# A change to a kernel

A Trainium2 kernel in raw Bass. Each change is traced through the code before it is run; then its result is given, and at the end why.

## The inputs

From the reference program:

~~~python
kernel_name = 'mk_decoder_postln_d2_seqx_r8_83b1b7'
~~~

The reference program's inputs, by name, type and shape:

~~~text
x: float32 [8, 128, 512]
ctx_4096: float32 [8, 128, 512]
L0_attn_Wq: float32 [512, 512]
L0_attn_bq: float32 [512]
L0_attn_Wk: float32 [512, 512]
L0_attn_bk: float32 [512]
L0_attn_Wv: float32 [512, 512]
L0_attn_bv: float32 [512]
L0_attn_Wo: float32 [512, 512]
L0_attn_bo: float32 [512]
L0_ffn_base_W: float32 [512, 512]
L0_ffn_gate_W: float32 [28, 512]
L0_ffn_lora_A: float32 [28, 8, 512]
L0_ffn_lora_B: float32 [28, 512, 8]
L1_attn_Wqkv: float32 [1536, 512]
L1_attn_q_ln_w: float32 [512]
L1_attn_q_ln_b: float32 [512]
L1_attn_k_ln_w: float32 [512]
L1_attn_k_ln_b: float32 [512]
L1_attn_Wout: float32 [512, 512]
L1_xattn_Wq: float32 [1536, 512]
L1_xattn_Wk: float32 [384, 512]
L1_xattn_Wv: float32 [384, 512]
L1_xattn_Wo: float32 [512, 1536]
L1_ffn_A: float32 [8, 16, 512]
L1_ffn_B: float32 [8, 512, 16]
L1_ffn_Wr: float32 [8, 512]
L1_ffn_br: float32 [8]
~~~

## The kernel

This version passes the check below. Parts that the changes do not touch are left out, as marked.

~~~python
from contextlib import ExitStack
import numpy as np
import concourse.bass as bass
from concourse import mybir
F32 = mybir.dt.float32
F32R = mybir.dt.float32r
ALU = mybir.AluOpType
ACT = mybir.ActivationFunctionType
AX = mybir.AxisListType.X
P = 128
B, L, D = 8, 128, 512
KT = D // P
SLOTS = 2
TRIPS = B // SLOTS
LAYERS = 6
H, HD = 32, 16
HT = P // HD
PAD = 2 * HD
CH = 4
NCH = H // CH
XH, XKV, XD = 16, 4, 96
XG = XH // XKV
WIDE, NARROW = 64, 32
XT = 2 * L
TOPK = int(2 * np.log(L))
NE, ER = 28, 8
GH = NE // 2
LH, LR = 8, 16
# ... lines 29 to 34 stand in the diff
def shape_constants():
    t = np.arange(L)
    ck, sk = np.arange(L // 2 + 1), np.arange(1, L // 2)
    cos_e = lambda n, f: np.cos(2 * np.pi * np.outer(n, f) / L)
    sin_e = lambda n, f: np.sin(2 * np.pi * np.outer(n, f) / L)
    same = np.concatenate([cos_e(t, ck), sin_e(t, sk)], 1)
    swap = np.concatenate([sin_e(t, ck), cos_e(t, sk)], 1)
    weight = np.where((ck == 0) | (ck == L // 2), 1.0, 2.0)
    inv1 = np.concatenate([weight * cos_e(t, ck), 2 * cos_e(t, sk)], 1).T / L
    inv2 = np.concatenate([-weight * sin_e(t, ck), 2 * sin_e(t, sk)], 1).T / L
    ctx_even = same.copy()
    ctx_even[L - 1, 0] += L
    odd = np.arange(1, 2 * L, 2)[: L // 2]
    ang = lambda n: 2 * np.pi * np.outer(n, odd) / (2 * L)
    lag_odd = np.concatenate([np.cos(ang(t)), np.sin(ang(t))], 1)
    full = np.arange(2 * L)
    co, so = np.cos(ang(full)), np.sin(ang(full))
    hold = lambda m: np.concatenate([m[: L - 1], m[L - 1:].sum(0, keepdims=True)], 0)
    ctx_odd = np.concatenate([hold(co), hold(so)], 1)
    ctx_odd_swap = np.concatenate([hold(so), hold(co)], 1)
    oute1 = np.concatenate([weight * cos_e(t, ck), 2 * cos_e(t, sk)], 1).T / (2 * L)
    oute2 = np.concatenate([weight * sin_e(t, ck), -2 * sin_e(t, sk)], 1).T / (2 * L)
    outo1 = np.concatenate([2 * np.cos(ang(t)), 2 * np.cos(ang(t))], 1).T / (2 * L)
    outo2 = np.concatenate([2 * np.sin(ang(t)), -2 * np.sin(ang(t))], 1).T / (2 * L)
    tables = [same, ctx_even, swap, ctx_odd, ctx_odd_swap, lag_odd, inv1, inv2, oute1, oute2, outo1, outo2]
    dft = np.stack(tables, 1).astype(np.float32)
    slopes = (1.0 / np.power(2.0, np.arange(1, H + 1, dtype=np.float32) * (8.0 / H))).astype(np.float64)
# ... lines 62 to 71 stand in the diff
        "dft": dft, "masks": masks.astype(np.float32),
        "small": np.ascontiguousarray(small.astype(np.float32)),
    }, [float(s) for s in slopes]
def nth(trip, per_trip, j, before=0):
    return trip * per_trip + (j + before)
def decoder(nc, a, out, slopes):
    A0, AC, MOE, A1, XA, FF = range(LAYERS)
    NORMED_BY_ACT = (FF,)
    TURNED = {A0: 0, MOE: 1, A1: 2, XA: 3, FF: 4}
    es = ExitStack()
    with es:
        place = [ARENA]
        def sb(name, shape, dt=F32):
            at = place[0]
            place[0] += -(-4 * int(np.prod(shape[1:])) // 32) * 32
            assert place[0] <= ARENA_END, (name, place[0])
            return nc.alloc_sbuf_tensor_at(name, shape, dt, offset=at)
        def sem(name):
            return es.enter_context(nc.semaphore(name))
        def per_slot(name):
            return [sem(f"{name}{s}") for s in range(SLOTS)]
        both = range(SLOTS)
        NG = NE + NE * ER
        NX, NKV = XH * XD, XKV * XD
# ... lines 96 to 98 left out
        wr = sb("wr", [P, WORDS], F32R)
# ... lines 100 to 104 left out
        AT_Q0, AT_O0 = LOW, LOW + 3 * 2 * KT * D
        AT_GL = HIGH
        AT_BASE = AT_GL + 2 * KT * NG
        AT_LB = AT_BASE + 2 * KT * D
        AT_QKV1 = LOW
        AT_O1 = AT_QKV1 + 2 * KT * 3 * D
        AT_XQ = HIGH
        AT_XK = AT_XQ + 2 * KT * NX
        AT_AL = AT_XK + 2 * KT * NKV
        AT_XV = LOW
        AT_XO = AT_XV + 2 * KT * NKV
        AT_BL = AT_XO + 2 * NXO * D
        w_qkv0 = [region(AT_Q0 + i * 2 * KT * D, KT, D) for i in range(3)]
        w_o0 = region(AT_O0, KT, D)
        w_gl, w_base = region(AT_GL, KT, NG), region(AT_BASE, KT, D)
        w_lb = region(AT_LB, 2, D, GH * ER)
        w_qkv1, w_o1 = region(AT_QKV1, KT, 3 * D), region(AT_O1, KT, D)
        w_xq, w_xk = region(AT_XQ, KT, NX), region(AT_XK, KT, NKV)
        w_xv, w_xo = region(AT_XV, KT, NKV), region(AT_XO, NXO, D)
        w_al, w_bl = region(AT_AL, KT, NL), region(AT_BL, 1, D)
        raw = [sb(f"raw{i}", [P, max(PIECE, KT * NL)]) for i in range(2)]
        table = nc.alloc_sbuf_tensor_at("table", [P, 12 * P], F32, offset=ARENA + 4 * (HIGH + 8192))
        bo_row, bv_row = table[:, 0:D], table[:, D:2 * D]
        (DX, DC, DCS, DO, DOS, DL, I1, I2, E1, E2, O1, O2) = [table[:, i * P:(i + 1) * P] for i in range(12)]
# ... lines 129 to 139 stand in the diff
        tank = [sb(f"tank{s}", [P, TANK]) for s in both]
        st = [sb(f"stats{s}", [P, 160]) for s in both]
        def early(name, shape, at):
            return nc.alloc_sbuf_tensor_at(name, shape, F32, offset=ARENA + 4 * (HIGH + at))
        lag2 = [early(f"lag2_{s}", [P, KT, 8], 8192 + 12 * P + 32 * s) for s in both]
        gate2 = [early(f"gate2_{s}", [P, 8], 8192 + 12 * P + 64 + 8 * s) for s in both]
        gates = [early(f"gates{s}", [P, 3, NE + 8], 8192 + 12 * P + 80 + 112 * s) for s in both]
        hTh = sb("hTh", [P, KT, SLOTS, 2, P], F32R)
        hTl = sb("hTl", [P, KT, SLOTS, 2, P], F32R)
        xk_split = sb("xk_split", [XD, SLOTS, 2, XT], F32R)
        bank = [[es.enter_context(nc.psum_tensor(f"bank{s}_{i}", [P, 512], F32)) for i in range(4)] for s in both]
        def xb(trip, s):
            return x_all[:, trip * SLOTS + s, :]
        def view(s, at, n, parts=P):
            return tank[s][0:parts, at:at + n]
        qT = [view(s, 0, 512) for s in both]
        kT = [cin[s][:, :] for s in both]
        kM = [view(s, 512, 512) for s in both]
        pp = [[view(s, 1024 + 512 * i, 512) for i in range(2)] for s in both]
        pT = [[view(s, 2048 + 512 * i, 512) for i in range(2)] for s in both]
        vv = [view(s, 3072, H * PAD) for s in both]
        sums, hd = ([pp[s][i] for s in both] for i in range(2))
        def values_of(s, e):
            return vv[s].rearrange("p (h x) -> p h x", x=2 * PAD)[:, :, e * (PAD + HD):e * (PAD + HD) + HD]
        def every_other(ap, e):
            return ap.rearrange("p (h e d) -> p h e d", e=2, d=HD)[:, :, e, :]
# ... lines 166 to 213 left out
        kT_ready = per_slot("kT_ready")
        v_ready = per_slot("v_ready")
        kM_ready = per_slot("kM_ready")
        scores_psum = per_slot("scores_psum")
        max_ready = per_slot("max_ready")
# ... lines 219 to 266 left out
        PIECES_A0 = 2 * TRIPS
        PIECES_MOE = PIECES_A0 + 2
        PIECES_A1 = PIECES_MOE + 4 * TRIPS
        PIECES_XQ = PIECES_A1 + 4 * TRIPS
        PIECES_XV = PIECES_XQ + KT
        PIECES_XO = PIECES_XV + NXO
        PIECES_FF = PIECES_XO + 2
        BN, MV, RSTD, SHIFT = slice(0, 6), slice(6, 8), slice(8, 9), slice(9, 10)
        QKBN, QKMV, QKRSTD = slice(12, 24), slice(24, 28), slice(28, 30)
        NEGMAX, ROWMAX, ROWSUM = slice(32, 64), slice(64, 96), slice(96, 128)
        LAGNEG, LAGSUM = slice(128, 132), slice(132, 136)
        TOP2 = slice(136, 144)
        ONE_A, ONE_B, ONE_C = slice(144, 145), slice(145, 146), slice(146, 147)
        EIGHT = slice(148, 156)
        def seq(trip, y, j=1):
            return nth(trip, 1, j, y * TRIPS)
        def turned(trip, y, ahead=0):
            return nth(trip, 1, 1 + ahead, TURNED[y] * TRIPS)
        def normed(trip, y, j):
            per_trip = [2 if z in NORMED_BY_ACT else 1 for z in range(LAYERS)]
            return nth(trip, per_trip[y], j, TRIPS * sum(per_trip[:y]))
        def one_of(trip):
            return nth(trip, 1, 1)
        def heads_of(c):
            first = c * CH // HT * HT + c % (HT // CH)
            return range(first, first + HT - HT // CH + 1, HT // CH)
        def head_columns(at, c):
            h = heads_of(c)
# ... lines 295 to 300 stand in the diff
            return nth(trip, 1, 1, TRIPS if y == FF else 0)
        def f32(ap):
            return ap.bitcast(F32)
        def tiles(ap, k=KT):
            return ap.rearrange("p (k t) -> p k t", k=k)
        def raw_w0(i, e):
            return tiles(tank[i // 2][:, i % 2 * KT * D:(i % 2 + 1) * KT * D])[:, :, e * D // 2:(e + 1) * D // 2]
        def half_w0(i, lo, e):
            return (*w_qkv0, w_o0)[i][lo][:, :, e * D // 2:(e + 1) * D // 2]
        def tile_of(name, at, n, trip):
            count = -(-n // PIECE)
            w = n // count
            return [(a[name][:, bass.ds(trip, 1), j * w:(j + 1) * w].rearrange("p k n -> p (k n)"), w, P,
                     trip * n + (at + j * w), KT * n) for j in range(count)]
        def all_tiles(name, at, k, n, parts=P):
            return [(a[name][:, i, :], n, parts, at + i * n, k * n) for i in range(k)]
        def pieces_during_A0(trip):
            return tile_of("w_gl", AT_GL, NG, trip) + tile_of("w_base", AT_BASE, D, trip)
        def pieces_after_A0():
            return all_tiles("w_lb", AT_LB, 2, D, GH * ER)
        def pieces_during_AC(trip):
            return tile_of("w_qkv1", AT_QKV1, 3 * D, trip) + tile_of("w_o1", AT_O1, D, trip)
        def pieces_during_A1(trip):
            return tile_of("w_xq", AT_XQ, NX, trip) + tile_of("w_xk", AT_XK, NKV, trip)
        def pieces_from_A1():
            return (all_tiles("w_xv", AT_XV, KT, NKV) + all_tiles("w_xo", AT_XO, NXO, D)
                    + [(a["w_al"].rearrange("p k n -> p (k n)"), KT * NL, P, AT_AL, KT * NL)] + all_tiles("w_bl", AT_BL, 1, D))
# ... lines 328 to 334 left out
        def _(sp):
            def row(src, b):
                return src[bass.ds(b, 1)].rearrange("b p d -> (b p) d")
            def load_x(b):
                sp.dma_start(x_all[:, b, :], row(a["x"], b)).then_inc(x_loaded[b] if b < SLOTS else x_rest, 16)
            def fetch(pieces, trip, per_trip, before, which):
                for p, (src, n, parts, _, _) in list(enumerate(pieces))[which]:
                    sp.wait_ge(w_split, nth(trip, per_trip, FREE + p - 1, before))
                    sp.dma_start(raw[p % 2][0:parts, 0:n], src).then_inc(raw_loaded[p % 2], 16)
            def load_context(src, b, s):
                sp.dma_start(cin[s][:, :], row(src, b)).then_inc(c_loaded[s], 16)
            def context_used(y, trip, s):
                if y == AC:
                    sp.wait_ge(ctxf_psum[s], nth(trip, 4, 4))
                else:
                    sp.wait_ge(xqT_psum[s], nth(trip, XKV, XKV))
            def store(trip, s):
                sp.wait_ge(x_ready[s], seq(trip, FF))
                sp.dma_start(row(out, trip * SLOTS + s), xb(trip, s)).then_inc(stored[s], 16)
            for b in range(SLOTS):
                load_x(b)
            sp.dma_start(masks[:, :, :], a["masks"]).then_inc(ld_masks, 16)
            for i, n in enumerate("qkvo"):
                sp.dma_start(tank[i // 2][:, i % 2 * KT * D:(i % 2 + 1) * KT * D], a["w0_" + n]).then_inc(ld_w0[i], 16)
                if i == 0:
                    sp.dma_start(cols[:, :, :], a["cols"]).then_inc(ld_c, 16)
                    sp.dma_start(bo_row, a["bo"].partition_broadcast(P)).then_inc(ld_c, 16)
                    sp.dma_start(bv_row, a["bv"].partition_broadcast(P)).then_inc(ld_c, 16)
                    sp.dma_start(br_row[:, :], a["br"].partition_broadcast(P)).then_inc(ld_c, 16)
                    sp.dma_start(small[:, :], a["small"]).then_inc(ld_small, 16)
            for b in range(SLOTS, B):
                load_x(b)
            during = {A0: (pieces_during_A0, 2, 0), AC: (pieces_during_AC, 4, PIECES_MOE), A1: (pieces_during_A1, 4, PIECES_A1)}
            def fetch_during(y, t, which):
                if y in during:
                    pieces, per_trip, before = during[y]
                    fetch(pieces(t), t, per_trip, before, which)
            def keep_fed(y, t):
                last = t == TRIPS - 1
                if y in (AC, XA) and not last:
                    for s in both:
                        context_used(y, t, s)
                        load_context(a["ctx" if y == AC else "ctxT"], t * SLOTS + (SLOTS + s), s)
                fetch_during(y, t, slice(2, 4))
                if y == A0 and last:
                    sp.wait_ge(x_biased, SLOTS * TRIPS)
                    for s in both:
                        sp.wait_ge(v_ready[s], TRIPS)
                    sp.dma_start(table[:, :], a["dft"]).then_inc(ld_c, 16)
                if y == A1 and last:
# ... lines 385 to 391 stand in the diff
                if y == FF:
                    for s in both:
                        store(t, s)
                if y == A0 and last:
                    fetch(pieces_after_A0(), 0, 0, PIECES_A0, slice(0, 2))
                y1, t1 = (y + 1, 0) if last else (y, t + 1)
                if y1 < LAYERS:
                    fetch_during(y1, t1, slice(0, 2))
            fetch_during(A0, 0, slice(0, 2))
            for y in range(LAYERS):
                for t in range(TRIPS):
                    keep_fed(y, t)
            for s in both:
                sp.wait_ge(stored[s], 16 * TRIPS)
        @block.tensor
        def _(pe):
            mm = nc.tensor.matmul
            def mm3(dst, lhs, rhs, start, stop):
                mm(dst, lhs[1], rhs[0], start=start, stop=False)
                mm(dst, lhs[0], rhs[1], start=False, stop=False)
                return mm(dst, lhs[0], rhs[0], start=False, stop=stop)
            def pair(w, *at):
                return w[0][at], w[1][at]
            ALL = slice(None)
            def xT(s, k):
                return hTh[:, k, s, 1, :], hTl[:, k, s, 1, :]
            def x_to_features(trip, s, y, ahead, b):
                t, of = (0, y + 1) if trip + ahead == TRIPS else (trip + ahead, y)
                if of > A0:
# ... lines 421 to 428 left out
            def q_k_first(trip):
                for s in both:
                    pe.wait_ge(xT_ready[s], turned(trip, A0))
                for i in range(2):
                    for m in range(KT):
                        pe.wait_ge(w0_ready, 2 * i + m // 2 + 1)
                        dst = bank[i][m // 2][:, m % 2 * 256:(m % 2 + 1) * 256]
                        for k in range(KT):
                            ins = mm3(dst, pair(w_qkv0[i], ALL, k, slice(m * P, (m + 1) * P)),
                                      (hTh[:, k, :, 1, :], hTl[:, k, :, 1, :]), k == 0, k == KT - 1)
                        if m % 2:
                            ins.then_inc(qk0_psum, 1)
            def v_first(trip, s):
                pe.wait_ge(w0_ready, 6)
                for k in range(KT):
                    ins = mm3(bank[s][2][:, :], xT(s, k), pair(w_qkv0[2], ALL, k), k == 0, k == KT - 1)
                ins.then_inc(v0_psum[s], 1)
            def project_second(trip, s, i, tiles_of=range(KT)):
                if i == 0:
                    pe.wait_ge(xT_ready[s], turned(trip, A1))
                for k in tiles_of:
                    ins = mm3(bank[s][i][:, :], xT(s, k), pair(w_qkv1, ALL, k, slice(i * D, (i + 1) * D)), k == 0, k == KT - 1)
                if KT - 1 in tiles_of:
                    ins.then_inc(proj_psum[s], 1)
            def normed_to_features(trip, s):
                pe.wait_ge(qkn_ready[s], one_of(trip))
                for i in (1, 0):
# ... lines 456 to 470 stand in the diff
                    pe.wait_ge(v_ready[s], attn(trip, l))
                else:
                    pe.wait_ge(probsT_ready[s], chunk(trip, l, c))
                for j in range(CH):
                    ins = nc.tensor.transpose(bank[s][2][:, j * P:(j + 1) * P], pp[s][c % 2][:, j * P:(j + 1) * P], ident)
                ins.then_inc(probsT_psum[s], 1)
            def weigh_values(trip, s, l, c):
                pe.wait_ge(probsT_ready[s], chunk(trip, l, c + 1))
                m, e = c // 2, c % 2
                for j, h in enumerate(heads_of(c)):
                    ins = mm(bank[s][3][j * PAD:(j + 1) * PAD, m * P:(m + 1) * P], vv[s][:, h * PAD:(h + 1) * PAD],
                             pT[s][c % 2][:, j * P:(j + 1) * P], start=e == 0, stop=e == 1)
                ins.then_inc(pv_done[s], 1)
            def sums_to_features(trip, s, l):
                pe.wait_ge(sums_ready[s], nth(trip, 2, 2, 2 * l * TRIPS))
                for m in range(KT):
                    ins = nc.tensor.transpose(bank[s][0][:, m * P:(m + 1) * P], sums[s][:, m * P:(m + 1) * P], ident)
                ins.then_inc(sumsT_psum[s], 1)
            def attention_out(trip, s, l):
                pe.wait_ge(oT_ready[s], attn(trip, l))
                if l == 0:
                    pe.wait_ge(w0_ready, 8)
                w = (w_o0, w_o1)[l]
                for k in range(KT):
                    ins = mm3(bank[s][3][:, :], (hTh[:, k, s, 0, :], hTl[:, k, s, 0, :]), pair(w, ALL, k), k == 0, k == KT - 1)
                ins.then_inc(branch_psum[s], 1)
            def context_spectrum(trip, s, i, ahead=0):
# ... lines 498 to 503 left out
                mm(bank[s][(2, 0, 1, 3)[i]][:, :], (DC, DCS, DO, DOS)[i], cin[s][:, :], start=True, stop=True
                   ).then_inc(ctxf_psum[s], 1)
            def x_spectrum(trip, s):
                pe.wait_ge(x_ready[s], seq(trip, A0))
                pe.wait_ge(ln_var[s], TRIPS * AC)
                mm(bank[s][3][:, :], DX, xb(trip, s), start=True, stop=True).then_inc(xf_psum[s], 1)
            def correlation(trip, s):
                pe.wait_ge(cross_ready[s], one_of(trip))
                for m in range(KT):
                    mm(bank[s][2][:, m * P:(m + 1) * P], pr[s][0][:, m * P:(m + 1) * P], I1, start=True, stop=False)
                    ins = mm(bank[s][2][:, m * P:(m + 1) * P], pr[s][1][:, m * P:(m + 1) * P], I2, start=False, stop=True)
# ... lines 515 to 520 left out
            def lag_spectrum(trip, s):
                pe.wait_ge(lagwT_ready[s], one_of(trip))
                pe.wait_ge(ctxf_ready[s], nth(trip, 4, 4))
                mm(bank[s][3][:, :], DX, pr[s][1], start=True, stop=True).then_inc(lagf_psum[s], 1)
                mm(bank[s][0][:, :], DL, pr[s][1], start=True, stop=True).then_inc(lagf_psum[s], 1)
            def shifted_sum(trip, s):
                for i, (t, src) in enumerate(((E1, lagv[s]), (E2, lage[s]), (O1, pr[s][0]), (O2, pr[s][1]))):
                    if i % 2 == 0:
                        pe.wait_ge(shift_ready[s], nth(trip, 2, i // 2 + 1))
                    ins = mm(bank[s][1][:, :], t, src, start=i == 0, stop=i == 3)
# ... lines 531 to 552 left out
            def cross_keys(trip):
                for s in both:
                    pe.wait_ge(cT_ready[s], one_of(trip))
                for i in range(NKV // P):
                    for k in range(KT):
                        ins = mm3(bank[i % 2][i // 2][:, :], pair(w_xk, ALL, k, slice(i * P, (i + 1) * P)),
# ... lines 559 to 570 left out
            def cross_q(trip, s, g):
# ... lines 572 to 576 left out
                for k in range(KT):
                    ins = mm3(bank[s][2][:, 0:n], xT(s, k), pair(w_xq, ALL, k, slice(g * n, (g + 1) * n)), k == 0, k == KT - 1)
# ... lines 579 to 584 left out
            def cross_scores(trip, s, g):
# ... lines 586 to 590 left out
                for i in range(2):
                    for j in range(2):
                        ins = mm3(bank[s][i][:, j * XT:(j + 1) * XT], pair(xqT[s], ALL, 0, slice((2 * i + j) * P, (2 * i + j + 1) * P)),
# ... lines 594 to 602 left out
            def cross_values(trip, s, g):
# ... lines 604 to 606 left out
                for tile in range(XG * XD // P):
                    for t in range(2):
                        for _, row, j, first, n in [at for at in places if at[0] == tile]:
                            ins = mm(bank[s][0][row:row + n, tile * P:(tile + 1) * P],
                                     xv[s][:, t * NKV + g * XD + first:t * NKV + g * XD + first + n],
                                     xpT[s][:, (2 * j + t) * P:(2 * j + t + 1) * P], start=t == 0, stop=t == 1)
                ins.then_inc(xo_psum[s], 1)
            def cross_out(trip, s, g):
                pe.wait_ge(xo_ready[s], nth(trip, XKV, g + 1))
                pe.wait_ge(w_split, FREE + PIECES_XV + XG * XD // P * (g + 1))
                n = XG * XD // P
                for m in range(n):
                    ins = mm3(bank[s][3][:, :], (hTh[:, m, s, 0, :], hTl[:, m, s, 0, :]), pair(w_xo, ALL, g * n + m),
                              g == 0 and m == 0, g == XKV - 1 and m == n - 1)
                if g == XKV - 1:
                    ins.then_inc(branch_psum[s], 1)
            def routes_and_low(trip, s):
                pe.wait_ge(xT_ready[s], turned(trip, FF))
                for k in range(KT):
                    ins = mm3(bank[s][0][:, 0:NL], xT(s, k), pair(w_al, ALL, k), k == 0, k == KT - 1)
                ins.then_inc(mix_psum[s], 1)
            def low_to_rank(trip, s):
                pe.wait_ge(mixed_ready[s], mix(trip, FF))
                nc.tensor.transpose(bank[s][2][:, 0:P], low[s], ident).then_inc(mixedT_psum[s], 1)
            def heads_out(trip, s):
                pe.wait_ge(mixedT_ready[s], mix(trip, FF))
                mm3(bank[s][3][:, :], (hTh[:, 0, s, 0, :], hTl[:, 0, s, 0, :]), pair(w_bl, ALL, 0), True, True).then_inc(branch_psum[s], 1)
            def each(step, trip, *args):
                for s in both:
# ... lines 636 to 642 stand in the diff
                probs_transpose(trip, 0, l, NCH - 1)
                each(weigh_values, trip, l, NCH - 2)
                sums_to_features(trip, 0, l)
                probs_transpose(trip, 1, l, NCH - 1)
                weigh_values(trip, 0, l, NCH - 1)
                sums_to_features(trip, 1, l)
                weigh_values(trip, 1, l, NCH - 1)
                if next_x is not None:
                    each(x_to_features, trip, next_x, 1, 1)
                each(attention_out, trip, l)
            def first_layer(trip, more):
                q_k_first(trip)
                v_first(trip, 0)
                each(scores, trip, 0, 0)
                v_first(trip, 1)
                self_attention(trip, 0, A0 if more else None)
            def autocorrelation(trip, more):
                each(x_spectrum, trip)
                each(context_spectrum, trip, 1)
                each(correlation, trip)
                for s in both:
                    for i in (2, 3):
                        context_spectrum(trip, s, i)
                lag_weights_to_lags(trip, 0)
# ... lines 667 to 683 left out
            each(x_to_features, 0, A0, 0, 1)
# ... lines 685 to 700 left out
            for trip in range(TRIPS):
# ... lines 702 to 708 left out
                scores(trip, 0, 1, 0)
                project_second(trip, 1, 2, range(KT // 2, KT))
                scores(trip, 1, 1, 0)
# ... lines 712 to 739 left out
        def _(act):
# ... lines 741 to 756 left out
            def qT_second(trip, s):
                act.wait_ge(qkT_psum[s], nth(trip, 2, 2))
                for m in range(KT):
                    ins = av(qT[s][:, m * P:(m + 1) * P], bank[s][0][:, m * P:(m + 1) * P], ACT.Identity,
                             bias=cols[:, 3, m:m + 1], scale=cols[:, 2, m:m + 1])
                ins.then_inc(qT_ready[s], 1)
            def probs(trip, s, l, c):
                act.wait_ge(max_ready[s], chunk(trip, l, c + 1))
                for j, h in enumerate(heads_of(c)):
                    blockp = pp[s][c % 2][:, j * P:(j + 1) * P]
                    ins = av(blockp, blockp, ACT.Exp, bias=st[s][:, NEGMAX.start + h:NEGMAX.start + h + 1],
                             scale=(HD ** -0.5 if l == 0 else slopes[h]),
# ... lines 769 to 845 left out
            def each(step, trip, *args):
                for s in both:
                    step(trip, s, *args)
            def first_layer(trip, more):
                for p in range(2):
                    split_hi(pieces_during_A0(trip), p, trip, 2, 0)
                for c in range(NCH):
# ... lines 853 to 855 left out
                if more:
                    each(xT_split, trip, A0, 1, 1)
                close_layer(A0, trip)
# ... lines 859 to 878 left out
            each(xT_split, 0, A0, 0, 1)
# ... lines 880 to 895 left out
            for trip in range(TRIPS):
                for p in range(4):
                    split_hi(pieces_during_A1(trip), p, trip, 4, PIECES_A1)
                each(qT_second, trip)
                for c in range(NCH):
# ... lines 901 to 915 left out
                        each(cross_q, trip, g + 1)
                    else:
                        each(xT_split, trip, XA, 1, 2)
                    for s in both:
                        if g + 1 < XKV:
                            cross_split(trip, s, g + 1)
                        cross_heads(trip, s, g)
                close_layer(XA, trip)
            for trip in range(TRIPS - 1):
                last_layer(trip, True)
            last_layer(TRIPS - 1, False)
        @block.gpsimd
        def _(pool):
            nc.gpsimd.memset(half[:, :], -0.5).then_inc(consts_ready, 1)
            for i in range(FREE):
                nc.gpsimd.memset(raw[i][:, 0:1], 0.0).then_inc(w_split, 1)
            for s in both:
                nc.gpsimd.memset(lag2[s][:, :, :], GONE).then_inc(consts_ready, 1)
                nc.gpsimd.memset(gate2[s][:, :], GONE).then_inc(consts_ready, 1)
                nc.gpsimd.memset(gates[s][:, :, :], GONE).then_inc(consts_ready, 1)
            pool.wait_ge(consts_ready, 1 + 3 * SLOTS)
            pool.wait_ge(ld_c, 64)
            def hold():
                pool.nop(nofuse=True)
# ... lines 940 to 956 stand in the diff
                nc.gpsimd.tensor_tensor(st[s][:, RSTD], st[s][:, MV][:, 1:2], half[:, 0:1], ALU.pow
                                        ).then_inc(ln_rstd[s], 1)
                if y in NORMED_BY_ACT:
                    pool.wait_ge(ln_rstd[s], normed(trip, y, 1))
                    hold()
                    nc.gpsimd.tensor_scalar(st[s][:, SHIFT], st[s][:, MV][:, 0:1], st[s][:, RSTD], -1.0, ALU.mult, ALU.mult
                                            ).then_inc(ln_rstd[s], 1)
            def rstd_qk(trip, s):
                pool.wait_ge(qk_var[s], one_of(trip))
                nc.gpsimd.tensor_tensor(st[s][:, QKRSTD], st[s][:, QKMV].rearrange("p (a b) -> p a b", b=2)[:, :, 1],
                                        half[:, 0:2], ALU.pow).then_inc(qk_rstd[s], 1)
            def split_lo(pieces, p, trip, per_trip, before):
                src, hi, lo = halves(pieces, p)
                pool.wait_ge(w_hi, nth(trip, per_trip, p + 1, before))
                nc.gpsimd.tensor_tensor(lo, src, f32(hi), ALU.subtract).then_inc(w_split, 1)
            def split(pieces, p, trip, per_trip, before, alone):
                src, hi, lo = halves(pieces, p)
                pool.wait_ge(raw_loaded[p % 2], loaded_piece(p, trip, per_trip, before))
                hold()
                nc.gpsimd.tensor_copy(hi, src).then_inc(w_hi_rest, 1)
                pool.wait_ge(w_hi_rest, nth(trip, per_trip, p + 1, alone))
                nc.gpsimd.tensor_tensor(lo, src, f32(hi), ALU.subtract).then_inc(w_split, 1)
            def each(step, *args):
                for s in both:
                    step(*args, s) if step is rstd else step(args[0], s, *args[1:])
            def zeros_around_values():
                for s in both:
                    nc.gpsimd.memset(vv[s], 0.0).then_inc(consts_ready, 1)
            pool.wait_ge(w0_ready, 8)
            zeros_around_values()
# ... lines 987 to 995 stand in the diff
                split(pieces_after_A0(), p, 0, 0, PIECES_A0, 0)
            for s in both:
                pool.wait_ge(branch_psum[s], TRIPS * (A0 + 1))
            for trip in range(TRIPS):
                for p in range(4):
                    split(pieces_during_AC(trip), p, trip, 4, PIECES_MOE, 2)
                each(rstd, AC, trip)
            for trip in range(TRIPS):
                each(rstd, MOE, trip)
            for s in both:
                pool.wait_ge(branch_psum[s], TRIPS * (MOE + 1))
            zeros_around_values()
            def second_attention(trip):
# ... lines 1009 to 1018 stand in the diff
            second_attention(TRIPS - 1)
            rest = pieces_from_A1()
            for s in both:
                pool.wait_ge(proj_psum[s], 3 * TRIPS)
            for p in range(KT):
                split(rest, p, 0, 0, PIECES_XQ, 2 + 4 * TRIPS)
            each(rstd, A1, TRIPS - 1)
            for s in both:
                pool.wait_ge(branch_psum[s], TRIPS * (A1 + 1))
            for p in range(KT, KT + NXO):
                split(rest, p, 0, 0, PIECES_XQ, 2 + 4 * TRIPS)
            for trip in range(TRIPS - 1):
                each(rstd, XA, trip)
            for s in both:
                pool.wait_ge(xs_psum[s], 2 * XKV * TRIPS)
            for p in range(KT + NXO, len(rest)):
                split(rest, p, 0, 0, PIECES_XQ, 2 + 4 * TRIPS)
            each(rstd, XA, TRIPS - 1)
            for trip in range(TRIPS):
                each(rstd, FF, trip)
        @block.vector
        def _(dve):
            v = nc.vector
            taken = [0]
# ... lines 1043 to 1058 left out
            def qT_kT_first(trip):
                for i, dst in enumerate((qT, kT)):
                    for b in range(2):
                        dve.wait_ge(qk0_psum, nth(trip, 4, 2 * i + b + 1))
                        src = bank[i][b][:, :].rearrange("p (m s t) -> p m s t", m=2, s=SLOTS)
                        for s in both:
                            ins = v.tensor_tensor(tiles(dst[s])[:, 2 * b:2 * b + 2, :], src[:, :, s, :],
                                                  cols[:, i, 2 * b:2 * b + 2].unsqueeze(2).broadcast_to([P, 2, P]), ALU.add)
# ... lines 1067 to 1090 left out
            def kT_second(trip, s, tiles_of):
# ... lines 1092 to 1095 left out
                ins.then_inc(kT_ready[s], 1)
            def maxima(trip, s, l, c):
                dve.wait_ge(scores_psum[s], chunk(trip, l, c + 1))
                if c >= 2:
                    dve.wait_ge(probsT_psum[s], chunk(trip, l, c - 1))
# ... lines 1101 to 1105 left out
                steps_done((A0, A1)[l], trip, ins)
                v.tensor_tensor(st[s][:, head_columns(NEGMAX, c)], st[s][:, head_columns(ROWMAX, c)],
                                neg_scale[l][:, head_columns(slice(0, H), c)], ALU.mult).then_inc(max_ready[s], 1)
            def probsT(trip, s, l, c):
                dve.wait_ge(probsT_psum[s], chunk(trip, l, c + 1))
                if c >= 2:
                    dve.wait_ge(pv_done[s], chunk(trip, l, c - 1))
                v.tensor_copy(pT[s][c % 2], bank[s][2][:, :]).then_inc(probsT_ready[s], 1)
            def reciprocal_sums(trip, s, l):
                dve.wait_ge(probs_ready[s], chunk(trip, l, NCH))
                v.reciprocal(st[s][:, ROWSUM], st[s][:, ROWSUM]).then_inc(sums_ready[s], 1)
                dve.wait_ge(sums_ready[s], nth(trip, 2, 1, 2 * l * TRIPS))
                v.tensor_copy(sums[s].rearrange("p (h d) -> p h d", h=H), st[s][:, ROWSUM].unsqueeze(2).broadcast_to([P, H, HD])
                              ).then_inc(sums_ready[s], 1)
            def heads(trip, s, l):
                dve.wait_ge(sumsT_ready[s], attn(trip, l))
                dve.wait_ge(pv_done[s], chunk(trip, l, NCH))
                v.tensor_tensor(hd[s], bank[s][3][:, :], sums[s], ALU.mult).then_inc(heads_ready[s], 1)
            def oT_split(trip, s, l):
                dve.wait_ge(inner_hi[s], turned(trip, (A0, A1)[l]))
                v.tensor_tensor(hTl[:, :, s, 0, :], tiles(hd[s]), f32(hTh[:, :, s, 0, :]), ALU.subtract).then_inc(oT_ready[s], 1)
            def residual(y, trip, s, at):
                dve.wait_ge(branch_psum[s], seq(trip, y))
                if y == A0:
# ... lines 1130 to 1164 left out
            def lag_softmax(trip, s):
                dve.wait_ge(lagexp_ready[s], one_of(trip))
                for m in range(KT):
                    at = slice(m * P, (m + 1) * P)
# ... lines 1169 to 1173 left out
                v.tensor_tensor(tiles(pr[s][0]), tiles(lage[s]), st[s][:, LAGSUM].unsqueeze(2).broadcast_to([P, KT, P]), ALU.mult
# ... lines 1175 to 1192 left out
            def gated(trip, s):
# ... lines 1194 to 1199 left out
                v.tensor_tensor(hg[s].rearrange("p (e r) -> p e r", e=NE), bank[s][0][:, NE:NG].rearrange("p (e r) -> p e r", e=NE),
                                e.unsqueeze(2).broadcast_to([P, NE, ER]), ALU.mult).then_inc(mixed_ready[s], 1)
# ... lines 1202 to 1246 left out
            def routed(trip, s):
# ... lines 1248 to 1251 left out
                v.tensor_tensor(low[s].rearrange("p (h r) -> p h r", h=LH), bank[s][0][:, 0:LH * LR].rearrange("p (h r) -> p h r", h=LH),
                                e.unsqueeze(2).broadcast_to([P, LH, LR]), ALU.mult).then_inc(mixed_ready[s], 1)
# ... lines 1254 to 1257 left out
            def each(step, trip, *args):
                for s in both:
                    step(trip, s, *args)
            def self_attention(trip, l):
                for c in range(NCH):
# ... lines 1263 to 1267 left out
                for s in both:
                    reciprocal_sums(trip, s, l)
                    probsT(trip, s, l, NCH - 1)
# ... lines 1271 to 1282 left out
            each(xT_split, 0, A0, 0, 1)
# ... lines 1284 to 1291 left out
            for i in (2, 3):
                v.tensor_tensor(cols[:, i, :], cols[:, i, :], q_scale, ALU.mult).then_inc(w0_ready, 1)
            dve.wait_ge(w0_ready, 8 + 2)
            def first_layer(trip, more):
# ... lines 1296 to 1298 left out
                if more:
                    each(xT_split, trip, A0, 1, 1)
                close_layer(A0, trip, 3)
# ... lines 1302 to 1343 left out
                each(xT_split, trip, A1, 1, 1)
                close_layer(A1, trip, 3)
            for trip in range(TRIPS):
                each(context_split, trip)
                each(cross_split, trip, 0)
                for g in range(XKV):
                    each(cross_max, trip, g)
                    each(cross_norm, trip, g)
                    each(cross_probsT, trip, g)
                    if g + 1 == XKV:
                        each(xT_split, trip, XA, 1, 2)
                    for s in both:
                        if g + 1 < XKV:
                            cross_split(trip, s, g + 1)
                        cross_heads(trip, s, g)
                close_layer(XA, trip, 3)
            for trip in range(TRIPS - 1):
                last_layer(trip, True)
            last_layer(TRIPS - 1, False)
def features_first(w):
    n, k = w.shape
    return np.ascontiguousarray(w.T.reshape(k // P, P, n).transpose(1, 0, 2))
def kernel(**inputs):
    import concourse.bacc as bacc
# ... lines 1368 to 1373 stand in the diff
    lora_b = i["L0_ffn_lora_B"].transpose(0, 2, 1).reshape(2, GH * ER, D).transpose(1, 0, 2)
    head = np.arange(XH).reshape(XH // 4, 4, 1) * XD
    by_column_tile = np.concatenate([(head + part).reshape(XH // 4, -1) for part in (np.arange(WIDE), np.arange(WIDE, XD))], 1).ravel()
    arrays = {
        "x": i["x"], "ctx": i["ctx_4096"], "ctxT": turned,
        **{"w0_" + n: features_first(i[f"L0_attn_W{n}"]).reshape(P, KT * D) for n in "qkvo"},
        "cols": np.stack([by_feature(i[n]) for n in (
            "L0_attn_bq", "L0_attn_bk", "L1_attn_q_ln_w", "L1_attn_q_ln_b",
            "L1_attn_k_ln_w", "L1_attn_k_ln_b")], 1),
        "bo": i["L0_attn_bo"], "bv": i["L0_attn_bv"], "br": i["L1_ffn_br"],
        "w_gl": features_first(np.concatenate([i["L0_ffn_gate_W"], lora_a], 0)),
        "w_base": features_first(i["L0_ffn_base_W"]),
        "w_lb": lora_b,
        "w_qkv1": features_first(i["L1_attn_Wqkv"]),
        "w_o1": features_first(i["L1_attn_Wout"]),
        "w_xq": features_first(i["L1_xattn_Wq"]), "w_xk": features_first(i["L1_xattn_Wk"][by_column_tile[:XKV * XD]]),
        "w_xv": features_first(i["L1_xattn_Wv"]), "w_xo": features_first(i["L1_xattn_Wo"][:, by_column_tile]),
        "w_al": features_first(np.concatenate([i["L1_ffn_A"].reshape(LH * LR, D), i["L1_ffn_Wr"]], 0)),
        "w_bl": i["L1_ffn_B"].transpose(0, 2, 1).reshape(LH * LR, 1, D),
        **consts,
    }
    arrays = {k: np.ascontiguousarray(v) for k, v in arrays.items()}
    arrays["dft"] = arrays["dft"].reshape(P, 12 * P)
    nc = bacc.Bacc("TRN2", target_bir_lowering=False, num_devices=1)
    aps = {k: nc.dram_tensor(f"{k}_dram", v.shape, F32, kind="ExternalInput").ap() for k, v in arrays.items()}
    out = nc.dram_tensor("out_dram", (B, L, D), F32, kind="ExternalOutput").ap()
# ... lines 1400 to 1402 left out
~~~

## The check

Each version is built for the chip and then run in the instruction-level simulator with its race detector on. The run must end, and the outputs must be finite and agree with the reference within bounds. A version can fail by a data race, a semaphore race, a deadlock, NaN or inf, wrong values, a read of memory that it has not written, or a refusal by the build. The simulator fills memory that was never written with NaN and refuses most reads of bytes that still belong to an earlier tile.

## Change 1, to the kernel above

~~~diff
--- before.py
+++ after.py
@@ -29,6 +29,7 @@
 EPS = 1e-5
 GONE = -3.0e38
 PICKED = -1.0e38
+HEAD_AT = [h for e in range(HT // CH) for h in range(e, HT, HT // CH)]
 ARENA, ARENA_END = 16512, 229344
 TANK = 4096
 PIECE = 512
@@ -62,10 +63,9 @@
     rel = t[None, :] - t[:, None]
     causal = rel <= 0
     masks = np.stack([np.eye(P), np.where(causal, 0.0, -1e30), np.where(causal, rel, -1e36)], 1)
-    even_odd = np.concatenate([np.arange(e, HT, 2) for e in range(HT // CH)])
-    head_rows = (np.arange(P)[:, None] // HD == even_odd[None, :]).astype(np.float32)
+    head_rows = (np.arange(P)[:, None] // HD % CH == np.arange(CH)[None, :]).astype(np.float32)
     neg_scale = np.stack([np.full(H, -1.0 / np.sqrt(HD)), -slopes], 0)
-    row_head = np.arange(KT)[None, :] * HT + np.arange(P)[:, None] // HD
+    row_head = np.arange(KT)[None, :] * HT + np.array(HEAD_AT)[np.arange(P)[:, None] // HD]
     q_scale = (1.0 / np.sqrt(HD)) / slopes[row_head]
     small = np.concatenate([head_rows, np.broadcast_to(neg_scale.reshape(1, -1), (P, 2 * H)), q_scale], 1)
     return {
@@ -129,11 +129,11 @@
         cols = sb("cols_sb", [P, 6, KT])
         br_row = sb("br_row", [P, LH])
         masks = sb("masks_sb", [P, 3, P])
-        small = sb("small_sb", [P, HT + 2 * H + KT])
+        small = sb("small_sb", [P, CH + 2 * H + KT])
         ident, mask0, rel1 = (masks[:, i, :] for i in range(3))
-        head_rows = small[:, 0:HT]
-        neg_scale = [small[:, HT + H * l:HT + H * (l + 1)] for l in range(2)]
-        q_scale = small[:, HT + 2 * H:]
+        head_rows = small[:, 0:CH]
+        neg_scale = [small[:, CH + H * l:CH + H * (l + 1)] for l in range(2)]
+        q_scale = small[:, CH + 2 * H:]
         half = sb("half", [P, 2])
         x_all = sb("x_all", [P, B, D])
         cin = [sb(f"cin{s}", [P, D]) for s in both]
@@ -295,6 +295,8 @@
             return slice(at.start + h.start, at.start + h.stop, h.step)
         def chunk(trip, l, j):
             return nth(trip, NCH, j, l * TRIPS * NCH)
+        def tile_pair(trip, l, j):
+            return nth(trip, KT, j, l * TRIPS * KT)
         def attn(trip, l):
             return nth(trip, 1, 1, l * TRIPS)
         def mix(trip, y):
@@ -385,7 +387,7 @@
                     fetch(pieces_from_A1(), 0, 0, PIECES_XQ, slice(0, 2))
                 if y in (A0, A1) and last:
                     for s in both:
-                        sp.wait_ge(kM_ready[s], (1 if y == A0 else 2) * TRIPS * NCH)
+                        sp.wait_ge(kM_ready[s], (1 if y == A0 else 2) * TRIPS * KT)
                         load_context(a["ctx" if y == A0 else "ctxT"], s, s)
                 if y == A1 and last:
                     fetch(pieces_from_A1(), 0, 0, PIECES_XQ, slice(2, None))
@@ -456,15 +458,17 @@
                     for m in range(KT):
                         ins = nc.tensor.transpose(bank[s][i][:, m * P:(m + 1) * P], pp[s][i][:, m * P:(m + 1) * P], ident)
                     ins.then_inc(qkT_psum[s], 1)
-            def scores(trip, s, l, c):
-                pe.wait_ge(kM_ready[s], chunk(trip, l, c + 1))
-                if c == 0 and l == 1:
+            def scores(trip, s, l, m):
+                pe.wait_ge(kM_ready[s], tile_pair(trip, l, m + 1))
+                if m == 0 and l == 1:
                     pe.wait_ge(qT_ready[s], one_of(trip))
-                if c >= 2:
-                    pe.wait_ge(max_ready[s], chunk(trip, l, c - 1))
-                m = c * CH // HT
-                mm(bank[s][c % 2][:, :], qT[s][:, m * P:(m + 1) * P], kM[s], start=True, stop=True
-                   ).then_inc(scores_psum[s], 1)
+                    pe.wait_ge(kT_ready[s], nth(trip, 2, 2))
+                if m >= 1:
+                    pe.wait_ge(max_ready[s], chunk(trip, l, 2 * m))
+                for e in range(2):
+                    rows = slice(e * P // 2, (e + 1) * P // 2)
+                    mm(bank[s][e][:, :], qT[s][rows, m * P:(m + 1) * P], kM[s][rows, :], start=True, stop=True
+                       ).then_inc(scores_psum[s], 1)
             def probs_transpose(trip, s, l, c):
                 pe.wait_ge(probs_ready[s], chunk(trip, l, c + 1))
                 if c == 0:
@@ -636,7 +640,8 @@
                     step(trip, s, *args)
             def self_attention(trip, l, next_x):
                 for c in range(1, NCH):
-                    each(scores, trip, l, c)
+                    if c % 2 == 0:
+                        each(scores, trip, l, c // 2)
                     each(probs_transpose, trip, l, c - 1)
                     if c >= 2:
                         each(weigh_values, trip, l, c - 2)
@@ -940,17 +945,16 @@
             def add_bias(trip, s):
                 pool.wait_ge(xT_psum[s], turned(trip, A0))
                 nc.gpsimd.tensor_tensor(xb(trip, s), xb(trip, s), bo_row, ALU.add).then_inc(x_biased, 1)
-            def mask_keys(trip, s, l, c):
-                if c > 0:
-                    pool.wait_ge(scores_psum[s], chunk(trip, l, c))
+            def mask_keys(trip, s, l, m):
+                if m > 0:
+                    pool.wait_ge(scores_psum[s], chunk(trip, l, 2 * m))
                 elif l == 0:
                     pool.wait_ge(qk0_ready, nth(trip, 2, 2))
-                if l == 1 and c < 2:
-                    pool.wait_ge(kT_ready[s], nth(trip, 2, c + 1))
-                m, j = c * CH // HT, c * CH % HT
+                if l == 1 and m < 2:
+                    pool.wait_ge(kT_ready[s], nth(trip, 2, m + 1))
                 nc.gpsimd.tensor_tensor(kM[s].rearrange("p (h t) -> p h t", h=CH),
                                         kT[s][:, m * P:(m + 1) * P].unsqueeze(1).broadcast_to([P, CH, P]),
-                                        head_rows[:, j:j + CH].unsqueeze(2).broadcast_to([P, CH, P]),
+                                        head_rows.unsqueeze(2).broadcast_to([P, CH, P]),
                                         ALU.mult).then_inc(kM_ready[s], 1)
             def rstd(y, trip, s):
                 pool.wait_ge(ln_var[s], seq(trip, y))
@@ -987,9 +991,9 @@
             for trip in range(TRIPS):
                 for p in range(2):
                     split_lo(pieces_during_A0(trip), p, trip, 2, 0)
-                for c in range(NCH):
-                    each(mask_keys, trip, 0, c)
-                    if c == 1:
+                for m in range(KT):
+                    each(mask_keys, trip, 0, m)
+                    if m == 0:
                         each(add_bias, trip)
                 each(rstd, A0, trip)
             for p in range(2):
@@ -1009,10 +1013,10 @@
                 for p in range(2):
                     split_lo(pieces_during_A1(trip), p, trip, 4, PIECES_A0)
                     rstd_qk(trip, p)
-                for c in range(NCH):
-                    each(mask_keys, trip, 1, c)
-                    if c in (1, 2):
-                        split_lo(pieces_during_A1(trip), c + 1, trip, 4, PIECES_A0)
+                for m in range(KT):
+                    each(mask_keys, trip, 1, m)
+                    if m in (0, 1):
+                        split_lo(pieces_during_A1(trip), m + 2, trip, 4, PIECES_A0)
             for trip in range(TRIPS - 1):
                 second_attention(trip)
                 each(rstd, A1, trip)
@@ -1368,6 +1372,10 @@
     from concourse.bass_utils import run_bass_kernel_spmd
     i = {k: np.asarray(v) for k, v in inputs.items()}
     consts, slopes = shape_constants()
+    by_half = (np.arange(KT)[:, None, None] * P + np.array(HEAD_AT)[None, :, None] * HD + np.arange(HD)).ravel()
+    halved = {n: i[n][by_half] for n in ("L0_attn_Wq", "L0_attn_Wk", "L0_attn_bq", "L0_attn_bk", "L1_attn_q_ln_w", "L1_attn_q_ln_b",
+                                         "L1_attn_k_ln_w", "L1_attn_k_ln_b")}
+    i.update(halved, L1_attn_Wqkv=i["L1_attn_Wqkv"][np.concatenate([by_half, D + by_half, 2 * D + np.arange(D)])])
     turned = i["ctx_4096"].transpose(0, 2, 1).reshape(B, KT, P, L).transpose(0, 2, 1, 3).reshape(B, P, D)
     by_feature = lambda b: b.reshape(KT, P).T
     lora_a = i["L0_ffn_lora_A"].reshape(NE * ER, D)
~~~

### Trace

1. Hunks, in order.
- `HEAD_AT`: module list [0,2,4,6,1,3,5,7] (HT=8, CH=4).
- `head_rows` becomes [128,4]; `row_head` uses `HEAD_AT`, and `q_scale` follows it.
- `small` goes from 76 to 72 columns, with its slices moved.
- `tile_pair`: count base KT=4.
- SP: the `kM_ready` threshold goes from TRIPS*NCH to TRIPS*KT.
- `scores`: one call per tile m, two matmuls on rows 0:64 and 64:128 into `bank[s][0]` and `bank[s][1]`; new `kT_ready` wait; `max_ready` wait moved.
- `self_attention`: scores on even c only.
- `mask_keys`: per m, one `kM` for eight heads.
- Pool loops of both attention layers run over m; `add_bias` and `split_lo` move.
- Host: rows of Wq, Wk, bq, bk, the q/k LN vectors and the q, k parts of Wqkv permuted by `by_half`.

2. Head mapping. Position m*128+16r+d receives feature m*128+16*HEAD_AT[r]+d. Rows 0..63 hold heads 0,2,4,6 of tile m and rows 64..127 hold 1,3,5,7. `head_rows[p,j]` is 1 where p//16 % 4 == j, so column block j of `kM` keeps row blocks j and 4+j. Contracting rows 0:64 gives head 2j in bank 0; rows 64:128 give head 2j+1 in bank 1. `heads_of(c)`: c=0 gives 0,2,4,6; c=1 gives 1,3,5,7; c=5 gives 17,19,21,23; c=7 gives 25,27,29,31. Chunk c=2m+e in bank e matches each.

3. Is a per-feature vector left in the old order? `cols` takes bq, bk and the four LN vectors, all in `halved`. The LN statistics run over the whole row, and a permutation does not alter mean or variance. `q_scale` multiplies `cols[:, 2]` and `cols[:, 3]` at position (p,m), and `row_head` = 8m + HEAD_AT[p//16] names the head there. V rows stay at `2*D + np.arange(D)`; Wv, Wo and Wout are untouched, so `vv` and the output keep their order. `i.update(halved, L1_attn_Wqkv=...)` evaluates its arguments first, so each array is permuted once. Values agree.

4. Shapes. `small` is 4+64+4=72 columns on the host and CH+2H+KT=72 in the tile. Bytes per partition: 288, against 304 padded to 320, so space shrinks. `head_rows.unsqueeze(2)` broadcasts [128,4,128] against `kM` viewed with h=4. Legal on Pool, with SBUF only.

5. Operand legality of the matmuls. lhsT is [64,128] and rhs is [64,512], both starting at partition 0 or both at 64. Output is 512 fp32, one bank. The Trainium skill on the tensor engine takes the row tile from the SBUF start partition, with 0/32/64/96 allowed. Could the two row tiles collide? The skill's PSUM page forbids different row tiles in one bank at once; here they go to banks 0 and 1. For the next m, rows 0:64 return to bank 0 only, after `max_ready`. Of the full-height neighbours, `v_first` and `probs_transpose` (bank 2) and `weigh_values` (bank 3) use other banks. Each matmul has start=True, so the written bits are cleared per bank.

6. `scores_psum`. Two increments per m give 8 per trip, still matching `chunk`. Trip 0, l=0: m=0 gives 1,2; m=3 gives 7,8. Trip 3, l=1: base 3*8+32=56, ending at 64. Maxima waits c+1: the bank-0 result raises the odd count, the bank-1 result the even one, and matmuls complete in program order.

7. `kM` reuse. `mask_keys` m=1 waits `scores_psum` >= 2, both readers of m=0; m=3 waits 6. At m=0 of a next trip in l=0, `qk0_ready` comes from Vector. Were that trip's `qT_kT_first` to follow the previous maxima, which waited for count 8, the old readers are finished. Its exact increment is in left-out lines, but c=0 previously faced the same reader, and the reader's count is unchanged.

8. `kM_ready`. One increment per m: `tile_pair(trip,l,m+1)` is 1 at the first, 11 at trip 2, m=2, l=0, 16 at the end of l=0, 17 at the first of l=1 and 32 at the last. SP waits 16 and 32, that is, every read of `kT` (which is `cin`) done. Both agree.

9. Bank reuse inside the loop. `scores` m=1 overwrites banks 0 and 1, read by maxima 0 and 1; it waits `max_ready` 2. m=3 waits 6. `max_ready` is incremented by the Vector instruction after the reads; `steps_done` precedes it. The writer has both readers behind that count.

10. Bank 1 is now written at m=0, earlier than before. Layer 0: q sits in `bank[0][0..1]`, k in `bank[1][0..1]`. `kM_ready` for m=0 follows `qk0_ready` 2 of 2; k (i=1) comes after q in the Vector loop, so the banks are drained. Layer 1: the k transposes sit in `bank[s][1]`, read by `kT_second`. Mask m=0 needs only its first part, which would leave the second unread. The added `pe.wait_ge(kT_ready[s], nth(trip, 2, 2))` covers it. Bank 0 is covered by `qT_ready`.

11. Does mask m=1 have its tile? Old c=2 read tile 1 after c=1 had waited `kT_ready` 2. New m=1 waits 2 itself, and m=0 waits 1 as old c=0 did. Tiles 2 and 3 follow on the same queue. No loss.

12. Deadlock in the loop. PE at c=2m waits `max_ready` 2m, i.e. maxima 2m-1. That needs `scores_psum` 2m (done with m-1) and `probsT_psum` 2m-2, i.e. the transpose of chunk 2m-3, issued at c=2m-2. Concretely, m=2 at c=4: maxima 3 needs transpose 1, issued at c=2. If Vector does probsT 2 before or after maxima 3, its transpose was issued at c=3, which has no scores. m=3 at c=6: maxima 5 needs transpose 3, issued at c=4. No cycle.

13. Does the new `kT_ready` wait make a cycle in layer 1? `scores(trip,0,1,0)` precedes the second half of slot 1's V projection and `scores(trip,1,1,0)`. The wait needs Vector's second `kT_second` for slot 0, which should depend on slot 0's transposes. If Vector drained slot 1's V first, PE would be stuck. Vector's order stands in left-out lines and cannot be read; old c=1 needed the same signal only later. A residual risk, with no printed cycle.

14. Pool moves. `add_bias` after m=0 waits `xT_psum`, already required by the projections feeding mask 0. `split_lo` pieces 2 and 3 now follow m=0 and m=1 (old c=1,2; same indices). ACT issues four `split_hi` before `qT_second`; pieces 2,3 need raw buffers released by pieces 0,1, split before mask 0. No wait on later Pool work.

15. Weighing. Mapping, counts and bank drains all agree on the printed lines. The riskiest new access is the m=0 write into `bank[s][1]` in layer 1, closed by the `kT_ready` wait on PE. What remains is the unseen Vector order, and a stale `kM_ready` count in a left-out line. The forecast is a pass.

Verdict before the run: it passes the check (chance of passing: 87 in 100).

### Result

The version passed the check. It also gave the right result on a Trainium2 chip.

## Why change 1 passed

A near version failed with a data race:

~~~text
PsumBankConflict: PSUM bank conflict (core 0): PE WRITE(bank0_1) and the earlier DVE READ(bank0_1) both use PSUM bank 1, partitions 0-31, and nothing orders them: the earlier instruction is DVE instruction #1210 and engine PE is only synchronized with DVE instructions through #1207.
[cut]
~~~

From that version to this one:

~~~diff
--- before.py
+++ after.py
@@ -463,4 +463,5 @@
                 if m == 0 and l == 1:
                     pe.wait_ge(qT_ready[s], one_of(trip))
+                    pe.wait_ge(kT_ready[s], nth(trip, 2, 2))
                 if m >= 1:
                     pe.wait_ge(max_ready[s], chunk(trip, l, 2 * m))
~~~

The weak place is the first `scores` call of a trip in the second attention. In the kernel before the change, that call wrote only `bank[s][0]`. The first write of the scores to `bank[s][1]` came with c=1. It waited for the second mask, and that mask waited for `kT_ready` 2 of the trip.

Now the m=0 call writes both banks, while its mask waits only for `kT_ready` 1 (`nth(trip, 2, m + 1)`). `normed_to_features` puts the turned keys into bank 1. Vector empties that bank through `kT_second`, in parts that each signal `kT_ready`. `qT_ready` covers bank 0 alone. What orders the second part's read before the write is `pe.wait_ge(kT_ready[s], nth(trip, 2, 2))`.

The near version differs only by that line. Its run stopped at a PE write to `bank0_1` after DVE read #1210, with PE synchronized only through #1207. The read is likely the second `kT_second` of slot 0 and the write likely the rows 64:128 matmul of m=0; the message gives the bank, partitions 0-31, the two engines and Vector's instruction number, but it names no call.

The deciding rule is in the code's counts, the message and the PSUM page: two engines must be ordered on a bank and quadrant. Later tiles are covered by `max_ready` 2m, which follows both maxima of the previous tile. The two half-height matmuls use different banks, since that page forbids different row tiles in one bank at once.

The trace in hindsight. The forecast was right. Step 10 decided it: mask m=0 proves only the first part of the keys, and the added `kT_ready` wait covers the rest of bank 1. Step 13 left open whether that wait could close a cycle with Vector's order in left-out lines; the run ended, so it does not in this program. The left-out count feared in step 15 did no harm either. Steps 3, 7 and 10 also lean on left-out LN or `qk0_ready` lines. The chip result is correct as well.

To carry over. When a merged step writes a PSUM bank earlier than before, list the last reader of each bank it now touches, and check that the waits reach that reader's final part and not just its first.
